# A change to a kernel

A Trainium2 kernel in raw Bass. Each change is traced through the code before it is run; then its result is given, and at the end why.

## The inputs

The reference program's inputs, by name, type and shape:

~~~text
x: float32 [8, 128, 64, 64]
L0_conv_w_theta: float32 [64, 128]
L0_conv_w_phi: float32 [64, 128]
L0_conv_w_g: float32 [64, 128]
L0_conv_w_last: float32 [128, 64]
L1_conv_conv_w: float32 [64, 128, 3, 3]
L1_conv_bn1_g: float32 [64]
L1_conv_bn1_b: float32 [64]
L1_conv_bn1_m: float32 [64]
L1_conv_bn1_v: float32 [64]
L1_conv_cg1_w: float32 [4, 64, 1, 1]
L1_conv_cg1_b: float32 [4]
L1_conv_cgbn_g: float32 [4]
L1_conv_cgbn_b: float32 [4]
L1_conv_cgbn_m: float32 [4]
L1_conv_cgbn_v: float32 [4]
L1_conv_cg2_w: float32 [64, 4, 1, 1]
L1_conv_cg2_b: float32 [64]
L1_conv_tau: float32 [8, 1, 1]
L2_conv_w: float32 [128, 128, 3, 3]
L2_conv_b_conv: float32 [128]
L2_conv_bias: float32 [128]
L2_conv_up_filter: float32 [12]
L2_conv_down_filter: float32 [12]
L3_conv_qkv_w: float32 [384, 128]
L3_conv_o1_w: float32 [128, 128]
L3_conv_o2_w: float32 [128, 128]
L3_conv_kln_w: float32 [8, 1, 16]
L3_conv_kln_b: float32 [8, 1, 16]
L3_conv_vln_w: float32 [8, 1, 16]
L3_conv_vln_b: float32 [8, 1, 16]
~~~

## The kernel

This version passes the check below. Parts that the changes do not touch are left out, as marked.

~~~python
import concourse.bass as bass
from concourse import mybir
from contextlib import ExitStack
import numpy as np
B, C, H, W = 8, 128, 64, 64
N = H * W
CB = 64
BW = 512
ROW_STEP = 27
MAX_LAG = 1
PAD_STEPS = (5, 8, 11, 14, 17, 20, 25)
Z_STEP = 2
NB = N // BW
MC = N // 128
TAPS = 9
MID = 4
CR = CB + MID
KH = W // 2 + 1
DIL = 3
XT = 20
FIR = 36
HP1 = H + 2 * DIL
HP2 = H + 4
HC = H + 2
HU = 2 * HC + 6
HK = HU // 2
NR = HU - 128
WR = (128 - 12) // 2 + 1
RC = 8
NRG = C // RC
CROWS = 6
NR2 = HC // CROWS
HEADS, HD = 8, 16
EPS_BN = 1e-5
GAIN = float(np.sqrt(2.0))
NG3 = N // 256
ORDER = [0, 4, 1, 5, 2, 6, 3, 7]
NGR = C // 2
GS = 13
SETUP = 12
START = 4
def rep(ap, dim, n):
    shape = list(ap.unsqueeze(dim).shape)
    shape[dim] = n
    return ap.unsqueeze(dim).broadcast_to(shape)
def build(nc, T, out):
    f32, f32r = mybir.dt.float32, mybir.dt.float32r
    ALU, ACT, AX = mybir.AluOpType, mybir.ActivationFunctionType, mybir.AxisListType
    ctx = ExitStack()
    with ctx:
        def sb(name, shape, dt=f32):
            return ctx.enter_context(nc.sbuf_tensor(name + "_sb", shape, dt))
        def sem(name):
            return ctx.enter_context(nc.semaphore(name))
        x_v = T["x"].rearrange("b c h w -> b c (h w)")
        out_v = out.rearrange("b c h w -> b c (h w)")
        X = sb("X", [C, N])
# ... lines 58 to 81 left out
        kvn = sb("kvn", [128, 2, 2, 2 * C + 1])
        onesq = sb("onesq", [128, 128])
        arena_at = -(-nc.sbuf_base // 64) * 64
        ARENA = (nc.sbuf_usable_end - arena_at) // 64 * 64
        def place(name, at, shape, dt=f32):
            size = -(-int(np.prod(shape[1:])) * 4 // 64) * 64
            assert at + size <= ARENA, name
            return nc.alloc_sbuf_tensor_at(name, shape, dt, offset=arena_at + at), at + size
        ThH, at = place("ThH", 0, [128, N], f32r)
        PhS, at = place("PhS", at, [128, N], f32r)
        ThL, at = place("ThL", at, [CB + 2, N], f32r)
        PhA, at = place("PhA", at, [CB + 2, N], f32r)
        TA, at = place("TA", at, [128, 2, BW], f32r)
        gH, at = place("gH", at, [128, MC, CB + 1], f32r)
        gL, at = place("gL", at, [128, MC, CB + 1], f32r)
        P, at = place("P", at, [128, 4, BW])
        PH, at = place("PH", at, [128, 4, BW], f32r)
        PL, at = place("PL", at, [128, 4, BW], f32r)
        Y, at = place("Y", at, [128, BW])
        rec, at = place("rec", at, [128, BW])
        upd, at = place("upd", at, [128, BW])
        mx8, at = place("mx8", at, [128, 4, NB])
        mxn, at = place("mxn", at, [128, 4])
        mxr, at = place("mxr", at, [128, 4], f32r)
        mxHL, at = place("mxHL", at, [128, 4, 2])
        pads_at = at
        PH1, at = place("PH1", pads_at, [128, HP1, HP1], f32r)
        PL1, _ = place("PL1", at, [128, HP1, HP1], f32r)
        PH2, at = place("PH2", pads_at, [128, HP2, HP2], f32r)
        PL2, _ = place("PL2", at, [128, HP2, HP2], f32r)
        c1_at = 0
        c1t, at = place("c1t", 0, [CB, 2, BW])
        c1s, at = place("c1s", at, [CB, 2, BW])
        Fc, at = place("Fc", at, [128, N])
        F1, at = place("F1", at, [128, W, CR])
        T1, at = place("T1", at, [128, KH, CR])
        FF, at = place("FF", at, [128, KH, CR])
        SG, at = place("SG", at, [CB, KH, 2, W])
        RG, at = place("RG", at, [MID, KH * W])
        GT, at = place("GT", at, [128, KH, CB])
        U, _ = place("U", c1_at, [KH, CB, 128])
        sqv, at = place("sqv", at, [128, 2, BW])
        rtv, at = place("rtv", at, [CB, 2, BW])
        absv, at = place("absv", at, [128, 2, BW])
        XhH, at = place("XhH", 0, [HC, HC, C], f32r)
        XhL, at = place("XhL", at, [HC, HC, C], f32r)
        Xc, ax = place("Xc", at, [128, HC * HC])
        Z, at = place("Z", at, [HK, 2, W, C])
# ... lines 130 to 134 left out
        XgH, at = place("XgH", at, [128, 2, 2, HC], f32r)
        XgL, at = place("XgL", at, [128, 2, 2, HC], f32r)
        S1H, at = place("S1H", at, [128, 2, 2 * HU], f32r)
        S1L, at = place("S1L", at, [128, 2, 2 * HU], f32r)
        Rl, at = place("Rl", at, [128, 2, 2 * HU])
        Yt, at = place("Yt", at, [128, 2, 2 * HU])
        Zr, at = place("Zr", at, [HK, 2, W - WR, C])
        sq3, at = place("sq3", 0, [128, 2, BW])
        ss3, at = place("ss3", at, [128, 4, 32])
        sd3, at = place("sd3", at, [128, 4, 32])
        rs3, at = place("rs3", at, [128, 4, 32])
        uu, at = place("uu", pads_at, [128, 2, BW])
        tt, at = place("tt", at, [128, 2, BW])
        oo, at = place("oo", at, [128, 2, BW])
        w1, at = place("w1", 0, [C, TAPS, CB])
        w3, at = place("w3", at, [C, TAPS, C])
        wkv, at = place("wkv", at, [C, 2 * C])
        bank = [ctx.enter_context(nc.psum_tensor(f"bank{i}", [128, BW], f32)) for i in range(8)]
        psT = (bank[2], bank[3], bank[6], bank[7])
        psS, psA, psY, psZ, psQ = bank[0:2], bank[3:5], (bank[2], bank[5]), bank[6], bank[7]
        x_in = [sem(f"x_in{k}") for k in range(NB)]
        w_in = sem("w_in")
        ups = sem("ups")
        consts = sem("consts")
        th_ready, ph_ready, g_ready = sem("th_ready"), sem("ph_ready"), sem("g_ready")
        thH_done, phH_done, thL_done, phL_done, phA_done, g_done = [sem(n) for n in ("thH_done", "phH_done", "thL_done", "phL_done", "phA_done", "g_done")]
        ta_ready, a_ready, a_used, mx_ready, row_ready, row_written = [sem(n) for n in ("ta_ready", "a_ready", "a_used", "mx_ready", "row_ready", "row_written")]
        s_ready, exp_done, ph_done, pl_even, pl_odd, pv_done, y_saved, z_ready, upd_ready, x1_done = [sem(n) for n in ("s_ready", "exp_done", "ph_done", "pl_even", "pl_odd", "pv_done", "y_saved", "z_ready", "upd_ready", "x1_done")]
        minus_set = sem("minus_set")
        f_padded = sem("f_padded")
        xr_padded, xg_padded = sem("xr_padded"), sem("xg_padded")
        mx_step, rec_ready, gh_done = sem("mx_step"), sem("rec_ready"), sem("gh_done")
        names = """setup zero1 p1H_done p1L_done c1_ready c1_moved c1_summed f_done tr_ready tr_act tr_dve
            gram_ready gram_step ht_ready ht_act ht_dve wt_ready wt_act r_ready r_done sg_ready sg_done cg_ready cg_used
            of_ready sq_done sqs_ready root_done xa_done il_ready il_act il_dve ik_ready abs_done xb_done
            fir_step r1_ready rr_done ry_done r3_ready zr_done z_added zero2 p2H_done p2L_done c2_ready c2_done xt_ready xt_act xt_dve xg_done s1_ready s1h_done s1_done s2_ready relu_done
            y_done s3_ready z_done s4_ready s4_act s4_dve
            tok_ready sq3_done ss_done sd_done rs_step kvn_done kv_step kv_ready kvm_done m_ready mi_done gt_ready gt_done
            u_ready u_done o2_ready t_done o_done""".split()
        (setup, zero1, p1H_done, p1L_done, c1_ready, c1_moved, c1_summed, f_done, tr_ready, tr_act, tr_dve,
         gram_ready, gram_step, ht_ready, ht_act, ht_dve, wt_ready, wt_act, r_ready, r_done, sg_ready, sg_done, cg_ready, cg_used,
         of_ready, sq_done, sqs_ready, root_done, xa_done, il_ready, il_act, il_dve, ik_ready, abs_done, xb_done,
         fir_step, r1_ready, rr_done, ry_done, r3_ready, zr_done, z_added, zero2, p2H_done, p2L_done, c2_ready, c2_done, xt_ready, xt_act, xt_dve, xg_done, s1_ready, s1h_done, s1_done, s2_ready, relu_done,
         y_done, s3_ready, z_done, s4_ready, s4_act, s4_dve,
         tok_ready, sq3_done, ss_done, sd_done, rs_step, kvn_done, kv_step, kv_ready, kvm_done, m_ready, mi_done, gt_ready, gt_done,
         u_ready, u_done, o2_ready, t_done, o_done) = [sem(n) for n in names]
        out_sem = [sem("out0"), sem("out1")]
        started = [t_done, pv_done, pl_even, pl_odd, z_ready, x1_done, a_ready, upd_ready, s1_done, y_done, z_done, s3_ready, s1_ready, o_done, *out_sem]
        block = ctx.enter_context(nc.Block())
        def plain(engine):
            engine.nop(nofuse=True)
        weights = [(ident, "ident"), (wth2, "wth2"), (wph2, "wph2"), (wg, "wg"), (wlast, "wlast"), (sumsel, "sumsel"),
# ... lines 187 to 191 left out
        def _(sp):
# ... lines 193 to 196 left out
            def finish(b, more):
                for k in range(NB):
                    ck = slice(k * BW, (k + 1) * BW)
                    sp.wait_ge(o_done, b * NB + (k + 1) + START)
                    sp.dma_start(out_v[b, :, ck], oo[:, k % 2, :]).then_inc(out_sem[k % 2], 16)
                    if more:
                        sp.wait_ge(t_done, b * NB + (k + 1) + START)
                        sp.dma_start(X[:, ck], x_v[b + 1, :, ck]).then_inc(x_in[k], 16)
            if B > 1:
                with sp.Fori(0, B - 1) as b:
# ... lines 207 to 210 left out
        def max_steps(i):
            lo, hi = 1, ROW_STEP - MAX_LAG
            return range((i - lo) * MC // (hi - lo), (i - lo + 1) * MC // (hi - lo)) if lo <= i < hi else range(0)
        def blocks(engine, b, one):
            one(b, 0, 0)
            plain(engine)
            with engine.Fori(0, NB // 2 - 1) as j2:
                one(b, j2 * 2 + 1, 1)
                one(b, j2 * 2 + 2, 0)
            one(b, NB - 1, 1)
        def is_first(j):
            return isinstance(j, int) and j == 0
        def is_last(j):
            return isinstance(j, int) and j == NB - 1
        def columns(j):
            return slice(j * BW, (j + 1) * BW) if isinstance(j, int) else bass.ds(j * BW, BW)
        @block.tensor
        def _(pe):
            def prep(b):
                for k in range(NB):
                    xk = X[:, k * BW:(k + 1) * BW]
                    pe.wait_ge(x_in[k], (b + 1) * 16)
                    if k >= 2:
                        pe.wait_ge(thL_done, b * NB + (k - 1))
                    pe.matmul(bank[k % 2][:, :], wth2[:, :], xk, start=True, stop=True).then_inc(th_ready, 1)
                    if k == 1:
                        pe.wait_ge(ta_ready, b * NB + 1)
                    if k >= 1:
                        pe.wait_ge(phL_done, b * NB + k)
                        maxpass(b * NB, 0, 4 * k - 4)
                        maxpass(b * NB, 0, 4 * k - 3)
                    if k >= 2:
                        pe.wait_ge(phL_done, b * NB + (k - 1))
                    pe.matmul(bank[(2, 5)[k % 2]][:, :], wph2[:, :], xk, start=True, stop=True).then_inc(ph_ready, 1)
                    if k >= 1:
                        maxpass(b * NB, 0, 4 * k - 2)
                        maxpass(b * NB, 0, 4 * k - 1)
                    if k >= 2:
                        pe.wait_ge(g_done, b * NB + (k - 1))
                    else:
                        pe.wait_ge(t_done, b * NB + START)
                    for s in range(4):
                        last = pe.matmul(bank[6 + k % 2][:, s * CB:(s + 1) * CB], X[:, k * BW + s * 128:k * BW + (s + 1) * 128],
                                         wg[:, :], start=True, stop=True)
                    last.then_inc(g_ready, 1)
                pe.wait_ge(phL_done, (b + 1) * NB)
                for s in range(MC - 4, MC):
                    maxpass(b * NB, 0, s)
            def maxpass(g, par, s):
                if s >= 2:
                    pe.wait_ge(a_used, g * MC + (s - 1))
                k, t = divmod(s, 4)
                pe.matmul(psA[s % 2][:, :], TA[:, par, t * 128:(t + 1) * 128], PhS[:, k * BW:(k + 1) * BW],
                          start=True, stop=True).then_inc(a_ready, 1)
            def rows(g):
                pe.wait_ge(mx_ready, g + 1)
                for t in range(4):
                    last = pe.matmul(psQ[CB:CB + 2, t * 128:(t + 1) * 128], mxHL[:, t, :], ident[:, :], start=True, stop=True)
                last.then_inc(row_ready, 1)
            def scores(i, blk):
                pe.matmul(psS[i % 2][:, :], PhS[:, i * 128:(i + 1) * 128], ThH[:, blk], start=True, stop=False)
                pe.matmul(psS[i % 2][:, :], PhA[:, i * 128:(i + 1) * 128], ThL[:, blk], start=False, stop=True).then_inc(s_ready, 1)
            def finish(g):
                pe.wait_ge(y_saved, g + 1)
                pe.wait_ge(upd_ready, g + START)
                pe.matmul(psQ[:, :], sumsel[:, :], Y[0:CB + 1, :], start=True, stop=True)
                pe.matmul(psZ[:, :], wlast[:, :], Y[0:CB, :], start=True, stop=True).then_inc(z_ready, 1)
            def one(b, j, par):
                g = b * NB + j
                for i in range(MC):
# ... lines 281 to 290 left out
                    if not is_last(j):
                        if i == 1:
                            pe.wait_ge(ta_ready, g + 2)
                            pe.wait_ge(a_used, (g + 1) * MC)
                        for s in max_steps(i):
# ... lines 296 to 384 left out
            def channel_attention(b):
                pe.wait_ge(gram_step, b * GS + 13)
                for r in range(NB):
                    if r >= 2:
                        pe.wait_ge(sq_done, b * NB + (r - 1))
                    pe.matmul(bank[2 + r % 2][:, :], att[:, :], Fc[:, r * BW:(r + 1) * BW], start=True, stop=True).then_inc(of_ready, 1)
                    if r >= 1:
                        squares(b, r - 1)
                squares(b, NB - 1)
            def squares(b, r):
                pe.wait_ge(sq_done, b * NB + (r + 1))
                if r >= 2:
                    pe.wait_ge(root_done, b * NB + (r - 1))
                pe.matmul(bank[5 + r % 2][0:CB, :], pairsum[:, :], sqv[:, r % 2, :], start=True, stop=True).then_inc(sqs_ready, 1)
# ... lines 399 to 447 left out
                def up(g):
                    if g >= 2:
                        pe.wait_ge(ry_done, b * NRG + (g - 1))
                    chans = slice(g * RC * NR, (g + 1) * RC * NR)
                    ps = bank[g % 2][0:RC * NR, 0:HU]
                    pe.matmul(ps, xrH[:, chans], upH[:, :], start=True, stop=False)
                    pe.matmul(ps, xrH[:, chans], upL[:, :], start=False, stop=False)
                    pe.matmul(ps, xrL[:, chans], upH[:, :], start=False, stop=True).then_inc(r1_ready, 1)
                def down(g):
                    pe.wait_ge(ry_done, b * NRG + (g + 1))
                    if g >= 2:
                        pe.wait_ge(zr_done, b * NRG + (g - 1))
                    n = RC * (W - WR)
                    for h in range(2):
                        last = pe.matmul(bank[6 + g % 2][0:HK, h * n:(h + 1) * n], YtR[:, g % 2, h * HK:(h + 1) * HK], dnr[:, :, :], start=True, stop=True)
                    last.then_inc(r3_ready, 1)
# ... lines 464 to 471 left out
            def resample(b):
                def up_rows(G, s):
                    pe.wait_ge(xg_done, 2 * (G + 1))
                    pe.wait_ge(s1_done, G - 1 + START)
                    for c in range(2):
                        ps = bank[s][0:HC, c * HU:(c + 1) * HU]
                        pe.matmul(ps, XgH[:, s, c, :], upH[:, :], start=True, stop=False)
                        pe.matmul(ps, XgH[:, s, c, :], upL[:, :], start=False, stop=False)
                        last = pe.matmul(ps, XgL[:, s, c, :], upH[:, :], start=False, stop=True)
                    last.then_inc(s1_ready, 1)
                def up_columns(G, s):
                    pe.wait_ge(s1_done, G + 1 + START)
                    pe.wait_ge(y_done, G - 1 + START)
                    ps = bank[2 + 2 * s][:, 0:2 * HU]
                    pe.matmul(ps, upH[:, 0:128], S1H[:, s, :], start=True, stop=False)
                    pe.matmul(ps, upH[:, 0:128], S1L[:, s, :], start=False, stop=False)
                    pe.matmul(ps, upL[:, 0:128], S1H[:, s, :], start=False, stop=True).then_inc(s2_ready, 1)
                def down_columns(G, s):
                    pe.wait_ge(y_done, G + 1 + START)
                    pe.wait_ge(z_done, G - 1 + START)
                    for c in range(2):
                        for h in range(2):
                            last = pe.matmul(bank[6 + s][0:HK, (c * 2 + h) * W:(c * 2 + h + 1) * W],
                                             Yt[:, s, c * HU + h * HK:c * HU + (h + 1) * HK], dnw[:, :], start=True, stop=True)
                    last.then_inc(s3_ready, 1)
# ... lines 497 to 500 left out
                with pe.Fori(0, NGR // 2 - 1) as j:
                    for s in range(2):
                        G = b * NGR + j * 2 + s
# ... lines 504 to 509 left out
            def down_rows(b, p):
                if p == 0:
                    pe.wait_ge(z_done, (b + 1) * NGR + START)
                if p == 7:
                    pe.wait_ge(z_added, b + 1)
                if p >= 2:
                    pe.wait_ge((s4_act, s4_dve)[p % 2], b * 4 + p // 2)
                for s in range(8):
                    for h in range(2):
                        last = pe.matmul(bank[p % 2][:, s * H:(s + 1) * H], Z[:, h, 8 * ORDER[p] + s, :], dnm[:, h, :], start=h == 0, stop=h == 1)
                last.then_inc(s4_ready, 1)
            def keys_values(b):
                def tokens(q):
                    pe.wait_ge(s4_act, b * 4 + (q // 4 + 1))
                    pe.wait_ge(s4_dve, b * 4 + (q // 4 + 1))
                    if q >= 4:
                        pe.wait_ge(kvn_done, b * NG3 + (q - 3))
                    for s in range(2):
                        last = pe.matmul(psT[q % 4][:, s * 2 * C:(s + 1) * 2 * C], X[:, 2 * q + s::W // 2], wkvc[:, :], start=True, stop=True)
                    last.then_inc(tok_ready, 1)
                def product(q):
                    pe.wait_ge(kvn_done, b * NG3 + (q + 1))
                    for s in range(2):
                        first, final = q == 0 and s == 0, q == NG3 - 1 and s == 1
                        pe.matmul(bank[4][:, 0:C + 1], kvn[:, q % 2, s, 0:C], kvn[:, q % 2, s, C:2 * C + 1], start=first, stop=final)
                        last = pe.matmul(bank[5][:, 0:C], onesq[:, :], kvn[:, q % 2, s, C:2 * C], start=first, stop=final)
                    last.then_inc(kv_ready, 1)
# ... lines 537 to 550 left out
                def second(k):
                    pe.wait_ge(u_done, b * NB + (k + 1))
                    if k >= 2:
                        pe.wait_ge(t_done, b * NB + (k - 1) + START)
                    pe.matmul(bank[6 + k % 2][:, :], o2t[:, :], uu[:, k % 2, :], start=True, stop=True).then_inc(o2_ready, 1)
# ... lines 556 to 563 left out
            def layers(b):
                conv1(b)
                spectra(b)
                channel_attention(b)
                inverse(b)
                conv2(b)
                rows_first(b)
                past(b)
                resample(b)
                keys_values(b)
                mlp(b)
# ... lines 575 to 577 left out
            with pe.Fori(0, B) as b:
                prep(b)
                pe.wait_ge(g_done, (b + 1) * NB)
                rows(b * NB)
                pe.wait_ge(thL_done, (b + 1) * NB)
                pe.wait_ge(phA_done, (b + 1) * NB)
                pe.wait_ge(row_written, b * NB + 1)
                scores(0, columns(0))
                scores(1, columns(0))
                pe.wait_ge(exp_done, b * NB * MC + 1)
                scores(2, columns(0))
                blocks(pe, b, one)
                layers(b)
        @block.scalar
        def _(act):
            def prep(b):
                for k in range(NB):
                    ck = slice(k * BW, (k + 1) * BW)
                    act.wait_ge(th_ready, b * NB + (k + 1))
                    act.activation(ThH[:, ck], psS[k % 2][:, :], ACT.Copy).then_inc(thH_done, 1)
                    act.wait_ge(ph_ready, b * NB + (k + 1))
                    act.activation(PhS[:, ck], bank[(2, 5)[k % 2]][:, :], ACT.Copy).then_inc(phH_done, 1)
                    act.wait_ge(g_ready, b * NB + (k + 1))
                    act.activation(gH[:, 4 * k:4 * k + 4, 0:CB], bank[6 + k % 2][:, 0:4 * CB].rearrange("p (s k) -> p s k", s=4), ACT.Copy).then_inc(gh_done, 1)
            def row(g, blk):
                act.wait_ge(row_ready, g + 1)
                act.activation(ThL[CB:CB + 2, blk], psQ[CB:CB + 2, :], ACT.Copy).then_inc(row_written, 1)
            def padded1(b, k):
                act.wait_ge(zero1, b + 1)
                act.wait_ge(x1_done, b * NB + (k + 1) + START)
                act.activation(PH1[:, DIL + 8 * k:DIL + 8 * k + 8, DIL:DIL + W], Xi[:, 8 * k:8 * k + 8, :], ACT.Copy).then_inc(p1H_done, 1)
            def save(g, par):
                act.wait_ge(pv_done, (g + 1) * MC + START)
                act.wait_ge(z_ready, g + START)
                act.activation(Y[0:CB + 1, :], psY[par][0:CB + 1, :], ACT.Copy).then_inc(y_saved, 1)
            def one(b, j, par):
                g = b * NB + j
                for i in range(MC):
                    act.wait_ge(s_ready, g * MC + (i + 1))
                    act.wait_ge((pl_even, pl_odd)[i % 2], g * (MC // 2) + ((i - 4) // 2 + 1) + START)
                    act.activation(P[:, i % 4, :], psS[i % 2][:, :], ACT.Exp).then_inc(exp_done, 1)
                    if i == 1 and not is_first(j):
                        save(g - 1, 1 - par)
# ... lines 621 to 625 left out
                    act.wait_ge(pv_done, g * MC + (i - 3) + START)
                    act.activation(PH[:, i % 4, :], P[:, i % 4, :], ACT.Copy).then_inc(ph_done, 1)
                if is_last(j):
                    save(g, par)
            def layer1(b):
                def feature(r):
                    act.wait_ge(c1_summed, b * NB + (r + 1))
                    act.activation(Fc[0:CB, r * BW:(r + 1) * BW], c1s[:, r % 2, :], ACT.Gelu, bias=bn1b[:, :], scale=bn1s[:, :]).then_inc(f_done, 1)
                for r in range(NB):
                    act.wait_ge(c1_ready, b * NB + (r + 1))
                    act.activation(c1t[:, r % 2, :], bank[r % 2][CB:128, :], ACT.Copy).then_inc(c1_moved, 1)
                    if r >= 1:
                        feature(r - 1)
# ... lines 639 to 641 left out
                for q in range(0, W // 4, 2):
                    act.wait_ge(tr_ready, b * 16 + (q + 1))
                    act.activation(F1[0:H, 4 * q:4 * q + 4, :], bank[2 + q % 2][0:H, 0:4 * CR].rearrange("p (w c) -> p w c", w=4), ACT.Copy).then_inc(tr_act, 1)
                act.wait_ge(gram_step, b * GS + 2)
                act.activation(den[:, 0:1], gdiag[:, 0:1], ACT.Sqrt, scale=float(N), bias=eps6[0:CB, :]).then_inc(gram_step, 1)
                for q in range(0, CR // 4, 2):
                    act.wait_ge(ht_ready, b * 17 + (q + 1))
                    for s in range(2):
                        last = act.activation(T1[s * W:(s + 1) * W, :, 4 * q:4 * q + 4], bank[5 + q % 2][0:W, 0:8 * KH].rearrange("p (c s k) -> p s k c", c=4, s=2)[:, s], ACT.Copy)
                    last.then_inc(ht_act, 1)
                act.wait_ge(gram_step, b * GS + 8)
                act.activation(aexp[:, :], alog[:, :], ACT.Exp, bias=amax[:, 0:1], accum_out=asum[:, 0:1]).then_inc(gram_step, 1)
                for q in range(5):
                    k0, k1 = 7 * q, min(7 * q + 7, KH)
                    act.wait_ge(wt_ready, b * 5 + (q + 1))
                    act.activation(FF[:, k0:k1, :], bank[q % 2][:, 0:(k1 - k0) * CR].rearrange("p (k c) -> p k c", c=CR), ACT.Copy).then_inc(wt_act, 1)
                for q in range(5):
                    k0, k1 = 8 * q, min(8 * q + 8, KH)
# ... lines 660 to 665 left out
                def root(r):
                    act.wait_ge(sqs_ready, b * NB + (r + 1))
                    if r >= 2:
                        act.wait_ge(xa_done, b * NB + (r - 1))
                    act.activation(rtv[:, r % 2, :], bank[5 + r % 2][0:CB, :], ACT.Sqrt).then_inc(root_done, 1)
# ... lines 671 to 678 left out
                for q in range(0, 16, 2):
                    act.wait_ge(il_ready, b * 16 + (q + 1))
                    act.activation(U[:, 4 * q:4 * q + 4, :], bank[q % 2][0:KH, :].rearrange("p (c w) -> p c w", c=4), ACT.Copy).then_inc(il_act, 1)
                def padded2(q):
                    act.wait_ge(xb_done, b * 8 + (q + 1))
                    act.activation(PH2[:, 2:2 + H, 2 + 8 * q:10 + 8 * q], Xi[:, :, 8 * q:8 * q + 8], ACT.Copy).then_inc(p2H_done, 1)
                act.wait_ge(zero2, b + 1)
                act.wait_ge(xa_done, (b + 1) * 8)
# ... lines 687 to 694 left out
            def layer2(b):
# ... lines 696 to 699 left out
                for q in range(XT):
                    n = min(4, HC - 4 * q) if q < 17 else min(4, NR - 4 * (q - 17))
                    to = XhH[:, 4 * q:4 * q + n, :] if q < 17 else XrH[0:HC, :, 4 * (q - 17):4 * (q - 17) + n].rearrange("p c k -> p k c")
                    act.wait_ge(xt_ready, b * XT + (q + 1))
                    act.activation(to, bank[2 + q % 4][0:HC, 0:n * C].rearrange("p (w c) -> p w c", w=n), ACT.Copy).then_inc(xt_act, 1)
                for g in range(NRG):
                    act.wait_ge(r1_ready, b * NRG + (g + 1))
# ... lines 707 to 709 left out
                def saved(G, s):
                    act.wait_ge(s1_ready, G + 1 + START)
                    act.activation(S1H[0:HC, s, :], bank[s][0:HC, 0:2 * HU], ACT.Copy).then_inc(s1h_done, 1)
                def relus(G, s):
                    act.wait_ge(s2_ready, G + 1)
                    act.wait_ge(y_done, G - 1 + START)
                    act.activation(Rl[:, s, :], bank[2 + 2 * s][:, 0:2 * HU], ACT.Relu, scale=0.8 * GAIN).then_inc(relu_done, 1)
# ... lines 717 to 721 left out
                with act.Fori(0, NGR // 2 - 1) as j:
                    for s in range(2):
                        G = b * NGR + j * 2 + s
# ... lines 725 to 727 left out
            def layer3(b):
                def deviations(q):
                    act.wait_ge(ss_done, b * NG3 + (q + 1))
                    act.activation(sd3[:, q % 4, :], ss3[:, q % 4, :], ACT.Sqrt, scale=1.0 / (HD - 1)).then_inc(sd_done, 1)
                def resampled(p):
                    act.wait_ge(s4_ready, b * 8 + (p + 1))
                    w = slice(8 * ORDER[p], 8 * ORDER[p] + 8)
                    act.activation(Xi[:, :, w], bank[p % 2][:, :].rearrange("p (w h) -> p h w", w=8), ACT.Copy).then_inc(s4_act, 1)
                resampled(0)
                for q in range(NG3):
# ... lines 738 to 746 left out
                def final(k):
                    act.wait_ge(t_done, b * NB + (k + 1) + START)
                    act.wait_ge(out_sem[k % 2], (b * (NB // 2) + k // 2) * 16 + START)
                    act.activation(oo[:, k % 2, :], tt[:, k % 2, :], ACT.Gelu).then_inc(o_done, 1)
# ... lines 751 to 763 left out
            with act.Fori(0, B) as b:
                prep(b)
                row(b * NB, slice(0, BW))
                blocks(act, b, one)
                layer1(b)
                layer2(b)
                layer3(b)
        @block.vector
        def _(v):
            def prep(b):
                for k in range(NB):
                    ck = slice(k * BW, (k + 1) * BW)
                    if k >= 1:
                        maximum(b * NB, 4 * k - 4)
                        maximum(b * NB, 4 * k - 3)
                    v.wait_ge(thH_done, b * NB + (k + 1))
                    v.tensor_tensor(ThL[0:CB, ck], bank[k % 2][0:CB, :], ThH[0:CB, ck].bitcast(f32), ALU.subtract).then_inc(thL_done, 1)
                    if k >= 1:
                        maximum(b * NB, 4 * k - 2)
                        maximum(b * NB, 4 * k - 1)
                    v.wait_ge(phH_done, b * NB + (k + 1))
                    v.tensor_tensor(PhS[CB:128, ck], bank[(2, 5)[k % 2]][CB:128, :], PhS[CB:128, ck].bitcast(f32), ALU.subtract).then_inc(phL_done, 1)
                    v.wait_ge(gh_done, b * NB + (k + 1))
                    v.tensor_tensor(gL[:, 4 * k:4 * k + 4, 0:CB], bank[6 + k % 2][:, 0:4 * CB].rearrange("p (s k) -> p s k", s=4),
                                    gH[:, 4 * k:4 * k + 4, 0:CB].bitcast(f32), ALU.subtract).then_inc(g_done, 1)
                for s in range(MC - 4, MC):
                    maximum(b * NB, s)
            def maximum(g, s):
                k, t = divmod(s, 4)
                v.wait_ge(a_ready, g * MC + (s + 1) + START)
                v.reduce_max(mx8[:, t, k:k + 1], psA[s % 2][:, :], AX.X).then_inc(a_used, 1)
            def maxima(g):
                v.wait_ge(a_used, (g + 1) * MC)
                v.reduce_max(mxn[:, :], mx8[:, :, :], AX.X).then_inc(mx_step, 1)
                v.wait_ge(mx_step, g * 2 + 1)
                v.tensor_copy(mxr[:, :], mxn[:, :]).then_inc(mx_step, 1)
                v.wait_ge(mx_step, g * 2 + 2)
                v.tensor_copy(mxHL[:, :, 0], mxr[:, :].bitcast(f32))
                v.tensor_tensor(mxHL[:, :, 1], mxn[:, :], mxr[:, :].bitcast(f32), ALU.subtract).then_inc(mx_ready, 1)
                v.wait_ge(mx_ready, g + 1)
            def padded1(b, k):
                v.wait_ge(p1H_done, b * NB + (k + 1))
                r = slice(DIL + 8 * k, DIL + 8 * k + 8)
                v.tensor_tensor(PL1[:, r, DIL:DIL + W], Xi[:, 8 * k:8 * k + 8, :], PH1[:, r, DIL:DIL + W].bitcast(f32), ALU.subtract).then_inc(p1L_done, 1)
            def quarter(g, q):
                v.wait_ge(z_ready, g + 1 + START)
                v.reciprocal(rec[:, q * 128:(q + 1) * 128], psQ[:, q * 128:(q + 1) * 128]).then_inc(rec_ready, 1)
            def update(g):
                v.wait_ge(rec_ready, 4 * (g + 1))
                v.wait_ge(x1_done, g + START)
                v.tensor_tensor(upd[:, :], psZ[:, :], rec[:, :], ALU.mult).then_inc(upd_ready, 1)
            def one(b, j, par):
                g = b * NB + j
                for i in range(MC):
                    if i == 0 and not is_last(j):
                        v.tensor_copy(TA[:, 1 - par, :], ThH[:, columns(j + 1)]).then_inc(ta_ready, 1)
                    if i % 2 == 0:
                        v.wait_ge(ph_done, g * MC + (i + 1))
                        v.tensor_tensor(PL[:, i % 4, :], P[:, i % 4, :], PH[:, i % 4, :].bitcast(f32), ALU.subtract).then_inc(pl_even, 1)
                    if not is_last(j):
                        for s in max_steps(i - MAX_LAG):
# ... lines 825 to 833 left out
            def layer1(b):
# ... lines 835 to 878 left out
                for r in range(NB):
                    v.wait_ge(root_done, b * NB + (r + 1))
                    ck = slice(r * BW, (r + 1) * BW)
                    v.tensor_tensor(X[0:CB, ck], X[0:CB, ck], rtv[:, r % 2, :], ALU.add).then_inc(xa_done, 1)
                for q in range(1, 16, 2):
                    v.wait_ge(il_ready, b * 16 + (q + 1))
                    v.tensor_copy(U[:, 4 * q:4 * q + 4, :], bank[q % 2][0:KH, :].rearrange("p (c w) -> p c w", c=4)).then_inc(il_dve, 1)
                def padded2(q):
                    v.wait_ge(p2H_done, b * 8 + (q + 1))
                    w = slice(2 + 8 * q, 10 + 8 * q)
                    v.tensor_tensor(PL2[:, 2:2 + H, w], Xi[:, :, 8 * q:8 * q + 8], PH2[:, 2:2 + H, w].bitcast(f32), ALU.subtract).then_inc(p2L_done, 1)
                for q in range(8):
                    v.wait_ge(abs_done, b * 8 + (q + 1))
# ... lines 892 to 896 left out
            def layer2(b):
# ... lines 898 to 912 left out
                for q in range(XT):
# ... lines 914 to 916 left out
                    v.wait_ge(xt_act, b * XT + (q + 1))
                    v.tensor_tensor(to, bank[2 + q % 4][0:HC, 0:n * C].rearrange("p (w c) -> p w c", w=n), of.bitcast(f32), ALU.subtract).then_inc(xt_dve, 1)
                def kept(g):
                    v.wait_ge(r3_ready, b * NRG + (g + 1))
                    v.tensor_copy(Zr[:, :, :, g * RC:(g + 1) * RC],
                                  bank[6 + g % 2][0:HK, 0:2 * RC * (W - WR)].rearrange("p (h c w) -> p h w c", h=2, c=RC)).then_inc(zr_done, 1)
# ... lines 923 to 932 left out
                def leaky(G, s):
                    v.wait_ge(relu_done, G + 1)
                    v.wait_ge(s3_ready, G - 1 + START)
                    v.scalar_tensor_tensor(out=Yt[:, s, :], in0=bank[2 + 2 * s][:, 0:2 * HU], scalar=0.2 * GAIN, in1=Rl[:, s, :],
                                           op0=ALU.mult, op1=ALU.add).then_inc(y_done, 1)
                def keep(G, s, c):
                    v.wait_ge(s3_ready, G + 1 + START)
                    v.tensor_copy(Z[:, :, :, c], bank[6 + s][0:HK, 0:4 * W].rearrange("p (c q w) -> p q w c", c=2, q=2)).then_inc(z_done, 1)
                def rest(G, s):
                    v.wait_ge(s1h_done, G + 1)
                    v.tensor_tensor(S1L[0:HC, s, :], bank[s][0:HC, 0:2 * HU], S1H[0:HC, s, :].bitcast(f32), ALU.subtract).then_inc(s1_done, 1)
                G0 = b * NGR
                v.wait_ge(xg_padded, b + 1)
# ... lines 946 to 948 left out
                with v.Fori(0, NGR // 2 - 1) as j:
                    for s in range(2):
                        G = b * NGR + j * 2 + s
# ... lines 952 to 960 left out
                def resampled(p):
                    v.wait_ge(s4_ready, b * 8 + (p + 1))
                    w = slice(8 * ORDER[p], 8 * ORDER[p] + 8)
                    v.tensor_copy(Xi[:, :, w], bank[p % 2][:, :].rearrange("p (w h) -> p h w", w=8)).then_inc(s4_dve, 1)
# ... lines 965 to 1015 left out
            v.tensor_scalar(cgs[:, :], den[0:MID, 1:2], cgp[:, 1:2], None, ALU.mult)
            v.tensor_tensor(rden[0:MID, 0:1], cgp[:, 0:1], cgp[:, 3:4], ALU.subtract).then_inc(setup, 1)
            v.wait_ge(setup, 6)
            v.tensor_tensor(amax[:, 0:1], bn[:, 2:3], bn1s[:, :], ALU.mult)
# ... lines 1020 to 1030 left out
            v.wait_ge(ups, 2)
            v.tensor_tensor(upL[0:HC, :], upm[:, :], upH[0:HC, :].bitcast(f32), ALU.subtract)
            v.tensor_scalar_mul(lncol[:, 2:3], lncol[:, 1:2], float(N))
            v.memset(onesq[:, :], 1.0)
# ... lines 1035 to 1038 left out
            v.wait_ge(setup, 8)
            v.tensor_tensor(w1s[:, :, CB:2 * CB], w1[:, :, :], w1s[:, :, 0:CB].bitcast(f32), ALU.subtract)
            v.tensor_tensor(w3L[:, :, :], w3[:, :, :], w3H[:, :, :].bitcast(f32), ALU.subtract)
            v.tensor_scalar_mul(wkm[:, :], wkm[:, :], 1.0 / HD).then_inc(setup, 1)
            v.wait_ge(setup, 9)
            v.tensor_tensor(wkvc[:, :].rearrange("p (g d) -> p g d", d=HD), wkv[:, :].rearrange("p (g d) -> p g d", d=HD),
                            rep(wkm[:, :], 2, HD), ALU.subtract).then_inc(setup, 3)
            with v.Fori(0, B) as b:
                prep(b)
# ... lines 1048 to 1053 left out
        def _(pool):
# ... lines 1055 to 1057 left out
            def add(j, g):
                pool.wait_ge(upd_ready, g + 1 + START)
                pool.tensor_tensor(X[:, columns(j)], X[:, columns(j)], upd[:, :], ALU.add).then_inc(x1_done, 1)
            def one(b, j, par):
                g = b * NB + j
                for i in range(1, MC, 2):
                    pool.wait_ge(ph_done, g * MC + (i + 1))
                    pool.tensor_tensor(PL[:, i % 4, :], P[:, i % 4, :], PH[:, i % 4, :].bitcast(f32), ALU.subtract).then_inc(pl_odd, 1)
                    if i == 17 and not is_first(j):
                        add(j - 1, g - 1)
                if is_last(j):
                    add(j, g)
            def zeros(parts, d, done):
                for part in parts:
                    for edge in (part[:, 0:d, :], part[:, d + H:, :], part[:, d:d + H, 0:d], part[:, d:d + H, d + W:]):
                        last = pool.memset(edge.bitcast(f32), 0.0)
                last.then_inc(done, 1)
            with pool.Fori(0, B) as b:
                pool.wait_ge(t_done, b * NB + START)
                plain(pool)
                pool.memset(PhA[CB:CB + 2, :].bitcast(f32), -1.0).then_inc(minus_set, 1)
                pool.wait_ge(minus_set, b + 1)
                plain(pool)
                pool.memset(gH[:, :, CB:CB + 1].bitcast(f32), 1.0)
                pool.memset(gL[:, :, CB:CB + 1].bitcast(f32), 0.0)
                pool.wait_ge(thH_done, b * NB + 1)
                plain(pool)
                pool.tensor_copy(TA[:, 0, :], ThH[:, 0:BW]).then_inc(ta_ready, 1)
                for k in range(NB):
                    ck = slice(k * BW, (k + 1) * BW)
                    pool.wait_ge(phH_done, b * NB + (k + 1))
                    plain(pool)
                    pool.tensor_copy(PhA[0:CB, ck], PhS[0:CB, ck]).then_inc(phA_done, 1)
                plain(pool)
                for q in range(2):
                    pool.wait_ge(out_sem[q], b * (NB // 2) * 16 + START)
                plain(pool)
                zeros((PH1, PL1), DIL, zero1)
                blocks(pool, b, one)
                pool.wait_ge(x1_done, (b + 1) * NB + START)
                pool.wait_ge(c1_ready, b * NB + 1)
                plain(pool)
                pool.memset(Fc[CB:128, :], 0.0)
                pool.memset(F1[H:128, :, :], 0.0).then_inc(f_padded, 1)
                pool.wait_ge(f_padded, b + 1)
                pool.wait_ge(c1_ready, (b + 1) * NB)
                plain(pool)
                zeros((PH2, PL2), 2, zero2)
                pool.wait_ge(xb_done, (b + 1) * 8)
                plain(pool)
                pool.memset(XrH[CB:128, :, :].bitcast(f32), 0.0)
                pool.memset(XrL[CB:128, :, :].bitcast(f32), 0.0).then_inc(xr_padded, 1)
                pool.wait_ge(c2_ready, (b + 1) * NR2)
                plain(pool)
                for part in (XgH, XgL, S1H, S1L):
                    last = pool.memset(part[CB:128].bitcast(f32), 0.0)
                last.then_inc(xg_padded, 1)
                pool.wait_ge(xg_padded, b + 1)
                pool.wait_ge(xt_dve, (b + 1) * XT)
                plain(pool)
                with pool.Fori(0, NGR // 2) as j:
                    for s in range(2):
                        pool.wait_ge(s1_ready, b * NGR + j * 2 + (s - 1) + START)
                        plain(pool)
                        pool.tensor_copy(XgH[0:HC, s, :, :], XhH[:, :, bass.ds((j * 2 + s) * 2, 2)].rearrange("p w c -> p c w")).then_inc(xg_done, 1)
                        pool.tensor_copy(XgL[0:HC, s, :, :], XhL[:, :, bass.ds((j * 2 + s) * 2, 2)].rearrange("p w c -> p c w")).then_inc(xg_done, 1)
# ... lines 1124 to 1185 left out
def kernel(**inputs):
    import concourse.bacc as bacc
    from concourse import mybir as _mybir
    from concourse.bass_utils import run_bass_kernel_spmd
    nc = bacc.Bacc("TRN2", target_bir_lowering=False, num_devices=1)
    arrays = host(inputs)
    T = {k: nc.dram_tensor(k, v.shape, _mybir.dt.float32, kind="ExternalInput").ap() for k, v in arrays.items()}
    out = nc.dram_tensor("out", (B, C, H, W), _mybir.dt.float32, kind="ExternalOutput").ap()
    build(nc, T, out)
    r = run_bass_kernel_spmd(nc, [arrays], core_ids=[0])
    return r.results[0]["out"]
~~~

## The check

Each version is built for the chip and then run in the instruction-level simulator with its race detector on. The run must end, and the outputs must be finite and agree with the reference within bounds. A version can fail by a data race, a semaphore race, a deadlock, NaN or inf, wrong values, a read of memory that it has not written, or a refusal by the build. The simulator fills memory that was never written with NaN and refuses most reads of bytes that still belong to an earlier tile. The race detector takes semaphore waits and drains, with what follows from them, as order. Queue order serves between TensorE's matmuls and transposes, except in the row-tile case below; on another engine it does not order a compute instruction's write after an earlier compute instruction's read, whatever the distance. It also counts as data races, when nothing orders them, two engines on one PSUM bank and 32-partition quadrant, reads included; two matmuls from different row tiles of one tiling mode into one bank and quadrant; and two Pool instructions in which different Q7 cores both read or both write the same 16 partitions, the cores being counted from each operand's start partition. A wait on an engine's compute instruction covers its earlier compute instructions. Most reads of SBUF or PSUM bytes last written under another tensor's name are refused, padding included.

## Change 1, to the kernel above

~~~diff
--- before.py
+++ after.py
@@ -94,6 +94,7 @@
         TA, at = place("TA", at, [128, 2, BW], f32r)
         gH, at = place("gH", at, [128, MC, CB + 1], f32r)
         gL, at = place("gL", at, [128, MC, CB + 1], f32r)
+        p_at = at
         P, at = place("P", at, [128, 4, BW])
         PH, at = place("PH", at, [128, 4, BW], f32r)
         PL, at = place("PL", at, [128, 4, BW], f32r)
@@ -105,6 +106,8 @@
         mxr, at = place("mxr", at, [128, 4], f32r)
         mxHL, at = place("mxHL", at, [128, 4, 2])
         pads_at = at
+        ThF, _ = place("ThF", p_at, [CB, 2, BW])
+        PhF, _ = place("PhF", p_at + 4 * BW * 2, [128, 2, BW])
         PH1, at = place("PH1", pads_at, [128, HP1, HP1], f32r)
         PL1, _ = place("PL1", at, [128, HP1, HP1], f32r)
         PH2, at = place("PH2", pads_at, [128, HP2, HP2], f32r)
@@ -160,7 +163,7 @@
         thH_done, phH_done, thL_done, phL_done, phA_done, g_done = [sem(n) for n in ("thH_done", "phH_done", "thL_done", "phL_done", "phA_done", "g_done")]
         ta_ready, a_ready, a_used, mx_ready, row_ready, row_written = [sem(n) for n in ("ta_ready", "a_ready", "a_used", "mx_ready", "row_ready", "row_written")]
         s_ready, exp_done, ph_done, pl_even, pl_odd, pv_done, y_saved, z_ready, upd_ready, x1_done = [sem(n) for n in ("s_ready", "exp_done", "ph_done", "pl_even", "pl_odd", "pv_done", "y_saved", "z_ready", "upd_ready", "x1_done")]
-        minus_set = sem("minus_set")
+        minus_set, thf_done, phf_done = sem("minus_set"), sem("thf_done"), sem("phf_done")
         f_padded = sem("f_padded")
         xr_padded, xg_padded = sem("xr_padded"), sem("xg_padded")
         mx_step, rec_ready, gh_done = sem("mx_step"), sem("rec_ready"), sem("gh_done")
@@ -231,7 +234,7 @@
                     xk = X[:, k * BW:(k + 1) * BW]
                     pe.wait_ge(x_in[k], (b + 1) * 16)
                     if k >= 2:
-                        pe.wait_ge(thL_done, b * NB + (k - 1))
+                        pe.wait_ge(thf_done, b * NB + (k - 1))
                     pe.matmul(bank[k % 2][:, :], wth2[:, :], xk, start=True, stop=True).then_inc(th_ready, 1)
                     if k == 1:
                         pe.wait_ge(ta_ready, b * NB + 1)
@@ -240,7 +243,7 @@
                         maxpass(b * NB, 0, 4 * k - 4)
                         maxpass(b * NB, 0, 4 * k - 3)
                     if k >= 2:
-                        pe.wait_ge(phL_done, b * NB + (k - 1))
+                        pe.wait_ge(phf_done, b * NB + (k - 1))
                     pe.matmul(bank[(2, 5)[k % 2]][:, :], wph2[:, :], xk, start=True, stop=True).then_inc(ph_ready, 1)
                     if k >= 1:
                         maxpass(b * NB, 0, 4 * k - 2)
@@ -595,8 +598,15 @@
                     ck = slice(k * BW, (k + 1) * BW)
                     act.wait_ge(th_ready, b * NB + (k + 1))
                     act.activation(ThH[:, ck], psS[k % 2][:, :], ACT.Copy).then_inc(thH_done, 1)
+                    if k >= 2:
+                        act.wait_ge(thL_done, b * NB + (k - 1))
+                    act.activation(ThF[:, k % 2, :], psS[k % 2][0:CB, :], ACT.Copy).then_inc(thf_done, 1)
                     act.wait_ge(ph_ready, b * NB + (k + 1))
                     act.activation(PhS[:, ck], bank[(2, 5)[k % 2]][:, :], ACT.Copy).then_inc(phH_done, 1)
+                    act.activation(PhA[0:CB, ck], bank[(2, 5)[k % 2]][0:CB, :], ACT.Copy).then_inc(phA_done, 1)
+                    if k >= 2:
+                        act.wait_ge(phL_done, b * NB + (k - 1))
+                    act.activation(PhF[CB:128, k % 2, :], bank[(2, 5)[k % 2]][CB:128, :], ACT.Copy).then_inc(phf_done, 1)
                     act.wait_ge(g_ready, b * NB + (k + 1))
                     act.activation(gH[:, 4 * k:4 * k + 4, 0:CB], bank[6 + k % 2][:, 0:4 * CB].rearrange("p (s k) -> p s k", s=4), ACT.Copy).then_inc(gh_done, 1)
             def row(g, blk):
@@ -776,13 +786,9 @@
                     if k >= 1:
                         maximum(b * NB, 4 * k - 4)
                         maximum(b * NB, 4 * k - 3)
-                    v.wait_ge(thH_done, b * NB + (k + 1))
-                    v.tensor_tensor(ThL[0:CB, ck], bank[k % 2][0:CB, :], ThH[0:CB, ck].bitcast(f32), ALU.subtract).then_inc(thL_done, 1)
                     if k >= 1:
                         maximum(b * NB, 4 * k - 2)
                         maximum(b * NB, 4 * k - 1)
-                    v.wait_ge(phH_done, b * NB + (k + 1))
-                    v.tensor_tensor(PhS[CB:128, ck], bank[(2, 5)[k % 2]][CB:128, :], PhS[CB:128, ck].bitcast(f32), ALU.subtract).then_inc(phL_done, 1)
                     v.wait_ge(gh_done, b * NB + (k + 1))
                     v.tensor_tensor(gL[:, 4 * k:4 * k + 4, 0:CB], bank[6 + k % 2][:, 0:4 * CB].rearrange("p (s k) -> p s k", s=4),
                                     gH[:, 4 * k:4 * k + 4, 0:CB].bitcast(f32), ALU.subtract).then_inc(g_done, 1)
@@ -1083,11 +1089,16 @@
                 pool.wait_ge(thH_done, b * NB + 1)
                 plain(pool)
                 pool.tensor_copy(TA[:, 0, :], ThH[:, 0:BW]).then_inc(ta_ready, 1)
+                pool.wait_ge(ta_ready, b * NB + 1)
                 for k in range(NB):
                     ck = slice(k * BW, (k + 1) * BW)
-                    pool.wait_ge(phH_done, b * NB + (k + 1))
+                    pool.wait_ge(thf_done, b * NB + (k + 1))
                     plain(pool)
-                    pool.tensor_copy(PhA[0:CB, ck], PhS[0:CB, ck]).then_inc(phA_done, 1)
+                    pool.tensor_tensor(ThL[0:CB, ck], ThF[:, k % 2, :], ThH[0:CB, ck].bitcast(f32), ALU.subtract).then_inc(thL_done, 1)
+                    pool.wait_ge(phf_done, b * NB + (k + 1))
+                    plain(pool)
+                    pool.tensor_tensor(PhS[CB:128, ck], PhF[CB:128, k % 2, :], PhS[CB:128, ck].bitcast(f32), ALU.subtract).then_inc(phL_done, 1)
+                pool.wait_ge(phL_done, (b + 1) * NB)
                 plain(pool)
                 for q in range(2):
                     pool.wait_ge(out_sem[q], b * (NB // 2) * 16 + START)
~~~

### Trace

1. The hunks in order.
   - `p_at` marks the start of `P`.
   - New tensors: `ThF` [64,2,512] at `p_at`, and `PhF` [128,2,512] at `p_at + 4096`.
   - New semaphores: `thf_done` and `phf_done`.
   - PE `prep`: the reuse of `bank[k % 2]` waits on `thf_done`, and the reuse of banks 2/5 waits on `phf_done`.
   - ScalarE `prep`: new copies to `ThF`, `PhA[0:CB]` and `PhF`.
   - VectorE `prep`: both subtractions and their waits on `thH_done` and `phH_done` are removed.
   - Pool: a wait on `ta_ready`, subtractions into `ThL` and `PhS[CB:128]`, a closing wait on `phL_done`; the `PhA` copy is gone.

2. Placement. ThH, PhS, ThL and PhA take 65536 bytes, TA 4096, gH and gL 8320 each, so `p_at` = 86272. `P` takes 8192 bytes. `ThF` covers 86272–90368 (P slots 0, 1) and `PhF` 90368–94464 (slots 2, 3). Neither reaches `PH`. The region was already inside the arena, so no space is added.

3. Do the new operands suit their engines? ScalarE reads PSUM `psS[k % 2][0:CB, :]` and `bank[...][CB:128, :]` and writes SBUF on the same partitions. Pool reads only `ThF`, `ThH`, `PhF` and `PhS`, all SBUF. The Trainium skill's PSUM page bars GpSimd from PSUM, and the staging copies exist for that. Each Pool subtraction has inputs and output starting at one partition, 0 or 64. f32r output from a Pool subtract already occurs for `PL`.

4. PSUM reuse on banks 0/1. At k=2 PE writes bank 0 after `thf_done >= b*8+1`. ScalarE's `ThH` and `ThF` reads of block 0 are the only readers left, and the second raises `thf_done`. At k=7 the wait is for 6, which is block 5, the last user of bank 1. `scores(0)` waits for `thL_done >= (b+1)*8`, which Pool raises after `thf_done` reached the same number. No overlap remains.

5. PSUM reuse on banks 2/5. Three ScalarE reads per block, the last raising `phf_done`. At k=2 PE waits for 1. After prep's loop, `pe.wait_ge(phL_done, (b + 1) * NB)` stands ahead of the score work, and Pool's eighth `phL_done` follows the eighth `phf_done`. Ordered.

6. Staging slots. Does ScalarE overwrite `ThF` while Pool reads it? At k=2 slot 0 waits `thL_done >= b*8+1`, meaning Pool's block 0 subtraction has ended; at k=7, 6, which is block 5 in slot 1. `PhF` is guarded the same way by `phL_done`. Pool's reads of `ThF` follow `thf_done`, which also covers the earlier `ThH` write; `phf_done` covers the earlier `PhS` write. The in-place update of `PhS[CB:128, ck]` is therefore ordered.

7. Can `ACT.Exp` into `P` overtake Pool's read of staging? Exp i=0 waits on `s_ready`; PE issued that score after `thL_done` and `phL_done` were complete. Closed. In reverse, do staging writes at batch b+1 meet older data there? `Z` starts at 85056 and overlaps. PE's last read of `Z` in `down_rows` precedes the next `th_ready`, which ScalarE waits on, and `z_done` and `z_added` order VectorE's writes before that. `P` itself was used earlier still. Names: `P` is written whole before each read; `PhF[0:64]` is never read.

8. `PhA[0:CB]` now comes from ScalarE at `ph_ready`, without Pool's `t_done` wait. ScalarE is past `final(7)`, which waits for the last `t_done`, and PE's earlier reads precede `ph_ready`. The -1 rows are partitions 64 and 65, disjoint. PE's wait on `phA_done`, now a ScalarE increment, no longer directly covers Pool's memsets of `PhA[CB:CB+2]`, `gH` and `gL`. Is that cover lost? `thL_done` and `phL_done` are now Pool increments later than those memsets, so PE's waits on them supply it.

9. Removed VectorE waits. `TA[:, 1 - par, :]` reads `ThH` blocks, formerly behind `thH_done`. The `gh_done` wait for 8 in prep remains, and ScalarE's `gH` copy comes after `ThH` in its stream, so the wait covers it.

10. Pool core ownership. `TA` copy on 128 partitions puts cores 4–7 on partitions 64–127, while the `PhS` subtraction starting at 64 puts cores 0–3 there. Is there a wait between? `pool.wait_ge(ta_ready, b * NB + 1)` follows the copy, and also covers the `gH`/`gL` memsets. The `ThL` subtraction uses cores 0–3 on partitions 0–63, the usual mapping, disjoint from 64–127. Afterwards `pool.wait_ge(phL_done, (b + 1) * NB)` precedes `zeros`, which returns to 128 partitions. Both transitions have a wait.

11. Can another increment meet the `ta_ready` wait? Each batch adds 1 from Pool and 7 from VectorE, 8 in all. VectorE's first of the batch follows `maximum(31)`, whose matmul follows Pool's eighth `phL_done`, hence after the Pool wait. The previous batch's increments precede `t_done`. The new semaphores each have one writer.

12. Cycle hunt. k=0: PE th, ph; ScalarE makes `ThF`, `PhA`, `PhF`; Pool copies `TA` from `ThH` and subtracts. k=1: PE waits `ta_ready` 1 and `phL_done` 1, both met; maxpass 0–3 needs VectorE's `maximum`, which follows only `gh_done` 1. k=2: PE waits `phL_done` 2; Pool needs `phf_done` 2, from ph(1), already issued. ScalarE's waits at k=2 need Pool's block 0. At k=7 the pattern is equal, lag one or two blocks. Pool's loop sits ahead of the `out_sem` waits, and needs nothing after them. No cycle.

13. Values. `PhA[0:CB]` is the same rounded Copy of the same PSUM rows as `PhS[0:CB]`. `ThL` and `PhS[CB:128]` are still full fp32 minus the rounded half.

14. The printed lines point to a pass. The riskiest new access is Pool's subtraction on `PhS[CB:128]` after 128-partition Pool work, closed by the `ta_ready` wait in front and the `phL_done` wait behind. Left-out parts of `one` and the layers could matter only for older uses of these bytes, which precede ScalarE's prep.

Verdict before the run: it passes the check (chance of passing: 88 in 100).

### Result

The version passed the check. It also gave the right result on a Trainium2 chip.

## Why change 1 passed

A near version failed with a data race:

~~~text
RaceCondition: Serialization hazard (Pool instruction with Q7 core 0 writing SBUF partitions 64-79 then Pool instruction with Q7 core 4 writing SBUF partitions 64-79): the earlier instruction is Pool instruction #25 and engine Pool is only synchronized with Pool instructions through #23 when the current instruction issues; two Q7 cores both reading, or both writing, the same 16 SBUF partitions at the same time can corrupt data and hang the Pool engine (seen on trn2 hardware). Make the Pool engine wait for the earlier instruction's completion before it issues the current one.
Earlier instruction:
[cut]
~~~

From that version to this one:

~~~diff
--- before.py
+++ after.py
@@ -1099,4 +1099,5 @@
                     plain(pool)
                     pool.tensor_tensor(PhS[CB:128, ck], PhF[CB:128, k % 2, :], PhS[CB:128, ck].bitcast(f32), ALU.subtract).then_inc(phL_done, 1)
+                pool.wait_ge(phL_done, (b + 1) * NB)
                 plain(pool)
                 for q in range(2):
~~~

The easiest break is on Pool at the end of the new loop. `pool.tensor_tensor(PhS[CB:128, ck], PhF[CB:128, k % 2, :], ...)` starts at partition 64, so Q7 cores 0–3 write partitions 64–127. The next Pool work, `zeros((PH1, PL1), DIL, zero1)`, memsets 128-partition tensors from partition 0, so cores 4–7 write those same partitions.

The rule comes from the message and the check text: two Q7 cores must not both write, or both read, the same 16 partitions in unordered Pool instructions. The GPSIMD page agrees that consecutive Pool instructions are no barrier between cores.

`pool.wait_ge(phL_done, (b + 1) * NB)` makes Pool wait for the eighth subtraction. The near version differs only by that line, and its message reports core 0, then core 4, writing partitions 64–79. The pair is likely the last `PhS` subtraction (#25) and the first edge memset of `PH1`. `plain(engine)` is only a `nop`, and the `out_sem` waits concern DMAs of the previous batch; neither supplies this order.

At the loop's front, `pool.wait_ge(ta_ready, b * NB + 1)` separates the 128-partition `TA` copy from the subtractions. In the kernel before the change the loop's copy was `PhA[0:CB, ck]`, starting at partition 0, so every partition kept its usual core.

The trace in hindsight. Step 10 decided it: it found the change of core ownership and named both waits. The near run confirms the rear one; removal of the `ta_ready` wait was not run.

Step 7 is false in "`Z` starts at 85056": `Xc, ax = place("Xc", at, ...)` leaves `at` at 67584, the end of `XhL`, so `Z` starts there and runs to 133120. It still overlaps the staging bytes, so the finding stands.

Step 8's "ScalarE is past `final(7)`" and step 7's order of older uses rest partly on left-out layer lines; the simulator's pass settles both for its race detector.

To carry over. When elementwise work with operands starting at partition 64 moves onto Pool, check that a completion wait or an explicit drain separates it on both sides from Pool work starting at partition 0, where both read or both write the same 16 partitions.
